# A change to a kernel

A Trainium2 kernel in raw Bass. Each change is traced through the code before it is run; then its result is given, and at the end why.

## The inputs

From the reference program:

~~~python
kernel_name = 'mk_gnn_resnorm_d2_gnn_r8_e5a633'
~~~

The reference program's inputs, by name, type and shape:

~~~text
x: float32 [6250, 256]
src: int32 [100000]
dst: int32 [100000]
L0_gnn_weight: float32 [512, 256]
L0_gnn_bias: float32 [256]
L1_gnn_W_gc: float32 [256, 256]
L1_gnn_b_gc: float32 [256]
L1_gnn_W_res: float32 [256, 256]
L1_gnn_b_res: float32 [256]
L1_gnn_Wg: float32 [256, 64]
L1_gnn_bg: float32 [64]
L1_gnn_w1: float32 [64, 256, 512]
L1_gnn_b1: float32 [64, 512]
L1_gnn_w2: float32 [64, 512, 256]
L1_gnn_b2: float32 [64, 256]
L1_gnn_gamma: float32 [256]
L1_gnn_beta: float32 [256]
~~~

## The kernel

This version passes the check below. Parts that the changes do not touch are left out, as marked.

~~~python
from contextlib import ExitStack
import concourse.bass as bass
from concourse import mybir
F32 = mybir.dt.float32
BF16 = mybir.dt.bfloat16
I32 = mybir.dt.int32
I16 = mybir.dt.int16
U8 = mybir.dt.uint8
F16 = mybir.dt.float16
U32 = mybir.dt.uint32
ALU = mybir.AluOpType
ACT = mybir.ActivationFunctionType
AX = mybir.AxisListType.X
P = 128
QUAD = 4
ROW = QUAD * P
WIN = 128
SUB = 32
GROUP = 8
WINS = GROUP // QUAD
# ... lines 21 to 23 left out
TABS = 3
PANEL_TILES = ((8, 9), (4, 21), (2, 74))
GROUP_PANELS = ((1, 1, 6),) * 9 + ((0, 2, 6), (0, 4, 4)) * 2
WINDOW = 4
# ... lines 28 to 33 left out
BANK_ROWS = 2
NORM_BANKS = 2
RING = 8
# ... lines 37 to 78 left out
def gnn_kernel(nc, x, src, dst, w0, bias0, w_gc, b_gc, w_res, b_res, w_gate, b_gate,
# ... lines 80 to 83 left out
    DC = D // P
    HC = H // P
    NT = -(-N // P)
    LAST = N - (NT - 1) * P
    NWIN = -(-EDGES // (2 * GROUP * P)) * 2 * WINS
    ET = QUAD * NWIN
    IT = ET // (2 * GROUP)
    assert IT == NT and NT % 2 == 1 and NT % SEVEN == 0 and D == 2 * P and NE <= P
    TD, groups = dense_plan()
    ST = (ET - TD) // GROUP
    ND = len(groups)
    assert ST * GROUP + TD == ET and WINDOW * (ND + 1) < ST and NT <= ST and ST % 2 == 0
    QROW0 = TD // QUAD
    CODES = SPAN * NT
# ... lines 98 to 100 left out
    units_at = [[] for _ in range(ST)]
    slices_at = [(0, 0, 0)] * ST
    for w, units in enumerate(groups):
        for u, unit in enumerate(units):
            units_at[WINDOW * w + u * WINDOW // len(units)].append((w,) + unit)
        for k in range(WINDOW):
            slices_at[WINDOW * (w + 1) + k] = (w, SLICES * k // WINDOW, SLICES * (k + 1) // WINDOW)
# ... lines 108 to 114 left out
    NU, NPAN = u, p
    panels_by = [PANELS * (w + 1) for w in range(ND)]
    assert NU * QUAD == TD and NPAN == PANELS * ND
    def panel_adds(st):
        w, k = st // WINDOW - 2, st % WINDOW
        return [(w, ADDS * k + j) for j in range(ADDS)] if 0 <= w < ND and ADDS * k < PANELS else []
    acc_sparse, acc_dense, acc_final = [], [], []
    a = 0
    for L in range(2):
        a += 1
        acc_sparse.append([])
        acc_dense.append([])
        for st in range(ST + 2):
# ... lines 128 to 131 left out
            if len(acc_dense[L]) == st // WINDOW - 2 and st % WINDOW == PANELS // ADDS - 1:
                acc_dense[L].append(a)
        acc_final.append(a)
    hist_first = [sum(WINS + len(units_at[k]) for k in range(st)) for st in range(ST)]
    HU = WINS * ST + NU
    FULL = EDGES // ROW
    REST = EDGES - FULL * ROW
    NG7 = NT // SEVEN
    CH = -(-NWIN // P)
    LASTROWS = NWIN - (CH - 1) * P
    ACCW = NT * P + WIN - 16
    assert ACCW >= N + WIN and ACCW >= NT * P
    ASSIGN = 2 * N
    YROWS = 2 * NT * P
    TURNS = -(-NT // 4)
    SLOTS = NE * CAP
    MAXBLK = NE + ASSIGN // P
    BL = -(-(MAXBLK + 8) // 8) * 8
    h_d = nc.dram_tensor("h_scratch", (NT * P, D), F32).ap()
    x2_d = nc.dram_tensor("x2_scratch", (NT * P, D), F32).ap()
    y_d = nc.dram_tensor("y_scratch", (YROWS, D), F32).ap()
    y01_d = nc.dram_tensor("y01_scratch", (NT * P, D), F32).ap()
    slot_d = nc.dram_tensor("slot_scratch", (SLOTS + P, 1), I32).ap()
    with ExitStack() as ctx:
        def sb(name, shape, dt):
            return ctx.enter_context(nc.sbuf_tensor(name, shape, dt))
        def sem(name):
            return ctx.enter_context(nc.semaphore(name))
        acc = sb("acc", [P, DC, ACCW], F32)
        X = sb("X", [P, NT, D], F32)
        Y = sb("Y", [P, NT, D], F32)
        idx_t = sb("idx_t", [P, ET], I32)
        rel_t = sb("rel_t", [P, ET - TD], BF16)
        code_t = sb("code_t", [P, TD], F32)
        codes3 = sb("codes", [P, 3, CODES], BF16)
        iota_code = sb("iota_code", [P, CODES], F16)
        far_t = sb("far_t", [P, ET], I16)
        lohi_t = sb("lohi_t", [P, 4, ET], U8)
        win_row = sb("win_row", [1, NWIN - QROW0 + NPAN], I32)
        gath = sb("gath", [P, 2, GROUP, D], F32)
        sums_work = sb("sums_work", [P, 2 * GROUP * WIN], F32)
        oh_lo = sb("oh_lo", [P, TABS, 2, 4, P], BF16)
        oh_hi = sb("oh_hi", [P, TABS, 2, 4, NT], BF16)
        xT = sb("xT", [P, DC, P], F32)
        w0_s = sb("w0_s", [P, 2 * DC, D], F32)
# ... lines 177 to 190 stand in the diff
        shift_at = sb("shift_at", [P, NWIN - QROW0], F32)
        part_col = sb("part_col", [P, 1], F32)
        ones_f = sb("ones_f", [P, P], F32)
# ... lines 194 to 202 stand in the diff
        codes = [codes3[:, k, :] for k in range(3)] + [
            w0_s[:, DC:2 * DC, :].rearrange("p c n -> p (c n)")[:, 0:CODES // 2].bitcast(BF16)]
        RC = len(codes)
        cols = CH * ROW
        srcI, dstI = (yflat[:, k * cols:(k + 1) * cols].bitcast(I32) for k in range(2))
        srcF, dstF = (yflat[:, k * cols:(k + 1) * cols] for k in range(2, 4))
        srcT, dstT, relT, maskT, hiT, tmpT, srcN, dstN = (
            yflat[:, 4 * cols + k * ET:4 * cols + (k + 1) * ET] for k in range(8))
        rows = yflat[0:1, 4 * cols + 8 * ET:]
        at_row = [0]
        def row_of(n):
            at_row[0] += n
            return rows[:, at_row[0] - n:at_row[0]]
        tile_min, row_min = row_of(ET), row_of(NWIN)
        pair_min, two_min = row_of(PANEL_TILES[0][1]), row_of(PANEL_TILES[2][1])
        base_row = row_of(ET)
        off_row = tile_min[:, TD:ET]
        assert 4 * cols + 8 * ET + at_row[0] <= NT * D
        wmin = small[:, 0:QUAD * CH]
        onehot = sums_work[:, 0:2 * GROUP * SUB].rearrange("p (b k w) -> p b k w", b=2, k=GROUP)
        at_work = 2 * GROUP * SUB
        part_s = sums_work[:, at_work:at_work + 2 * WINS * D].rearrange("p (b q d) -> p b q d", b=2, q=WINS)
        at_work += 2 * WINS * D
        shift_s = sums_work[:, at_work:at_work + 2 * WINS * WIN].rearrange("p (b q w) -> p b q w", b=2, q=WINS)
        assert at_work + 2 * WINS * WIN <= 2 * GROUP * WIN
        gflat = gath[:, :, :, :].rearrange("p a k d -> p (a k d)")
        aflat = acc[:, :, :].rearrange("p c n -> p (c n)")
        at = [0]
        def carve(flat, n, pattern=None, dt=F32, **dims):
            a = flat[:, at[0]:at[0] + n]
            at[0] += n
            if dt is not F32:
                a = a.bitcast(dt)
            return a.rearrange(pattern, **dims) if pattern else a
        sums_s = carve(gflat, 2 * D, "p (b c n) -> p b c n", b=2, c=DC)
        blk_e, blk_s, blk_new = (gflat[0:1, 2 * D + k * BL:2 * D + (k + 1) * BL].bitcast(I32) for k in range(3))
        assert 3 * BL <= 2 * D + 2 * D
        x2_s = carve(gflat, 2 * D, "p (b d) -> p b d", b=2)
        junk = carve(gflat, 2 * D, "p (b d) -> p b d", b=2)
        stats = carve(gflat, 6 * NT, "p (t s) -> p t s", s=6)
        row_t = carve(gflat, 8 * NT, "p (k t) -> p k t", k=8)
        SS, RN, SUM, DIFF, VAR, RSTD, NMR, T0 = range(8)
        assert at[0] <= 2 * GROUP * D
# ... lines 246 to 251 left out
        assert at[0] <= 2 * GROUP * D - PAIR
        slot_flat = [sums_work[:, GROUP * WIN * h:GROUP * WIN * (h + 1)] for h in range(2)] + [
            w0_s[:, :, :].rearrange("p c n -> p (c n)"), gflat[:, 2 * GROUP * D - PAIR:2 * GROUP * D]]
# ... lines 255 to 262 left out
        both = carve(gflat, G * NE // 2, "p (t e) -> p t e", t=G, dt=BF16)
        before = carve(gflat, NE // 2, dt=BF16)
# ... lines 265 to 270 left out
        pick = oh_lo[:, :, :, :, :].rearrange("p a s t n -> p (a s t n)").bitcast(F32)[:, 0:2 * G * NE] \
# ... lines 272 to 283 left out
        assert at[0] <= 2 * GROUP * D
# ... lines 285 to 304 left out
        at[0] = GROUP * D
# ... lines 306 to 341 left out
        hist_ready = sem("hist_ready")
        hist_done = sem("hist_done")
        acc_step = sem("acc_step")
        gath_full = [sem(f"gath_full{k}") for k in range(2 * GROUP)]
# ... lines 346 to 442 left out
        def bcast(vec, n=P):
            return vec.rearrange("(a n) -> a n", a=1).to_broadcast([n, vec.shape[0]])
        def load_w2(eng, e, b, cond=None):
            eng.dma_start(w2_s[:, b, :, :], w2[ds(e, 1), :, :].rearrange(
                "a (c p) d -> p (a c) d", p=P), cond=cond).then_inc(w2_full[b], 16)
            eng.dma_start(b2_s[:, b, :], b2[ds(e, 1), :].to_broadcast([P, D]), cond=cond
# ... lines 449 to 575 left out
        def _(pool):
# ... lines 577 to 582 left out
            pool.iota(iota_lo[:, :], pattern=[[1, P]], base=0, channel_multiplier=0,
                      allow_small_or_imprecise_dtypes=True).then_inc(const_set, 1)
            pool.iota(iota_code[:, :], pattern=[[1, CODES]], base=0, channel_multiplier=0,
# ... lines 586 to 595 left out
            def layer(L, table):
                for t in range(ET - TD):
                    half, k = t // GROUP % 2, t % GROUP
                    if k % 2 == 0:
                        wait_count(pool, pairs_done, ((ET - TD) * L + t) // 2 - GROUP + 1)
# ... lines 601 to 603 left out
                    ).then_inc(gath_full[half * GROUP + k], 16)
            def far_gathers(L, table):
                pool.wait_ge(acc_step, acc_final[L])
# ... lines 607 to 618 left out
            def stage(_, tiles):
                for i in tiles:
                    pool.tensor_tensor(X[:, ds(i, 1), :], X[:, ds(i, 1), :], bias_s[:, :].unsqueeze(1), ALU.add
# ... lines 622 to 685 left out
        def _(act):
# ... lines 687 to 711 left out
            def keep_part(L, st):
                g = ST * L + st
                act.wait_ge(pairs_done, GROUP // 2 * (g + 1))
# ... lines 715 to 717 left out
            def clear_sums(cols):
                n = cols.stop - cols.start if isinstance(cols, slice) else 2 * P
                return act.activation(acc[:, :, cols], small[:, 12:13].unsqueeze(2).to_broadcast([P, DC, n]), ACT.Copy)
            act.wait_ge(fill_set, 2)
            clear_sums(slice(0, ACCW)).then_inc(acc_step, 1)
            for st in range(ST):
                if st < NT:
                    act.dma_start(y_d[2 * P * st:2 * P * (st + 1), :].rearrange("(p r) d -> p r d", p=P),
                                  zero_s[:, :].unsqueeze(1).to_broadcast([P, 2, D])).then_inc(y_cleared, 16)
# ... lines 727 to 735 left out
            act.activation(rdeg[:, RS_IN, :], rdeg[:, R_IN, :], ACT.Sqrt)
            act.activation(rdeg[:, RS_OUT, :], rdeg[:, TMP, :], ACT.Sqrt).then_inc(sqrt_done, 1)
# ... lines 738 to 742 left out
            def square(_, tiles):
# ... lines 744 to 752 left out
                else:
                    clear_sums(slice(P * tiles[0], ACCW)).then_inc(acc_step, 1)
# ... lines 755 to 772 left out
            for st in range(ST):
# ... lines 774 to 804 left out
            for i in range(NT):
                last = act.activation(X[:, i, :], X[:, i, :], ACT.Copy, scale=rdeg[:, SQ_OUT, i:i + 1])
# ... lines 807 to 846 left out
            def norm_rows(g):
                act.wait_ge(norm_known, g + 1)
                for i, n in norm_groups[g]:
                    bank = banks[i // BANK_ROWS % RING]
                    for k in range(n):
                        last = act.activation(X[:, i + k, :], bank[:, k * D:(k + 1) * D], ACT.Identity,
# ... lines 853 to 866 left out
        def _(pe):
# ... lines 868 to 875 left out
                                        ident[0:m, 0:m])
                last.then_inc(tabs_turned, 1)
            pe.wait_ge(tabs_made, 3)
            for c in range(CH):
                for h in range(QUAD):
                    last = pe.transpose(banks[c][0:1, h * P:(h + 1) * P], wmin[:, QUAD * c + h:QUAD * c + h + 1],
                                        ident[:, :])
            last.then_inc(wmin_turned, 1)
            pe.wait_ge(base_made, 1)
            pe.matmul(banks[2][:, 0:512], ones_f[0:1, :], base_row[:, 0:512], start=True, stop=True)
            pe.matmul(banks[3][:, 0:ET - 512], ones_f[0:1, :], base_row[:, 512:ET], start=True, stop=True
                      ).then_inc(base_spread, 1)
            pe.matmul(banks[0][:, 0:ET - TD], ones_f[0:1, :], off_row, start=True, stop=True
                      ).then_inc(base_spread, 1)
            pe.wait_ge(tabs_made, 4)
            pe.matmul(banks[1][0:1, 0:1], small[:, 9:10], ones_f[:, 0:1], start=True, stop=True
                      ).then_inc(flag_summed, 1)
            pe.wait_ge(win_set, 1)
            pe.wait_ge(tabs_done, 2 * CH)
            pe.wait_ge(weights_in, 3 * 16)
            def sums(L, st):
                g = ST * L + st
                half = st % 2
                pe.wait_ge(onehot_ready, g + 1)
                wait_count(pe, part_ready, g)
                for k in range(GROUP):
                    q, t = k // QUAD, k % QUAD
                    pe.wait_ge(gath_full[half * GROUP + k], 16 * (g // 2 + 1))
                    last = pe.matmul(PARTB[SUB * t:SUB * (t + 1), q * D:(q + 1) * D], onehot[:, half, k, :],
                                     gath[:, half, k, :], start=True, stop=True)
                    if k % 2 == 1:
                        last.then_inc(pairs_done, 1)
            def shift(L, st):
                g = ST * L + st
                pe.wait_ge(shift_ready, g + 1)
                pe.wait_ge(part_ready, g + 1)
                if st > 0:
                    pe.wait_ge(acc_step, acc_sparse[L][st - 1])
                for q in range(WINS):
                    for c in range(DC):
                        last = pe.matmul(SHIFTB[:, (q * DC + c) * WIN:(q * DC + c + 1) * WIN],
# ... lines 917 to 929 stand in the diff
                for j in range(max(a, lo), min(b, hi)):
                    c, h = j // NT, j % NT
                    if j == 0:
                        pe.wait_ge(evac_done, 2 * (NPAN * L + panels_by[w]))
                        if w > 1:
                            pe.wait_ge(acc_step, acc_dense[L][w - 2])
                        if L == 0 and w == 0:
# ... lines 937 to 943 stand in the diff
                _, offset, tiles, first, last_part = part
                for k in range(tiles):
                    t = offset + k
                    pe.wait_ge(code_ready, n + t + 1)
                    halves_free = [max(2 * p + h + 1 - len(BB[L]), 2 * NPAN * L) for h in range(2)]
                    if k == 0 and first:
                        wait_count(pe, evac_done, halves_free[0])
                    start, stop = first and k == 0, last_part and k == tiles - 1
                    code = codes[(n + t) % RC]
                    (a0, a1), (b0, b1) = HALVES
                    pe.matmul(half_bank(L, p, 0)[:, 0:SPAN * (a1 - a0)], oh_lo[:, e % TABS, 0, t, :], code[:, SPAN * a0:SPAN * a1],
                              start=start, stop=stop)
                    if k == 0 and first:
                        wait_count(pe, evac_done, halves_free[1])
                    pe.matmul(half_bank(L, p, 1)[:, 0:SPAN * (b1 - b0)], oh_lo[:, e % TABS, 0, t, :], code[:, SPAN * b0:SPAN * b1],
                              start=start, stop=stop).then_inc(code_done, 1)
            def turn_x(L, i):
                if L == 0 and i % SEVEN == 0:
                    pe.wait_ge(x_in[i // SEVEN], 32 if i == NT - SEVEN else 16)
                wait_count(pe, prep_done, NT * L + i)
                for c in range(DC):
                    last = pe.transpose(TB[:, c * P:(c + 1) * P], X[:, i, c * P:(c + 1) * P], ident[:, :])
                last.then_inc(x_turned, 1)
            def prep(L, i):
                pe.wait_ge(xT_ready, NT * L + i + 1)
                for c in range(DC):
                    last = pe.matmul(MB[:, 0:D], xT[:, c, :], w0_s[:, c, :], start=(c == 0), stop=(c == DC - 1))
                last.then_inc(prep_mm, 1)
            def step(L, st):
# ... lines 973 to 979 stand in the diff
                lo, hi = slices_at[st][1:]
                chunks = 1 + sum(len(unit[2]) for unit in units_at[st])
                k = 1
                dense(L, st, lo, lo + (hi - lo) // chunks)
                if st > 0:
                    shift(L, st - 1)
                for _, _, unit_parts in units_at[st]:
                    pe.wait_ge(hist_ready, e + 1)
                    for part in unit_parts:
                        build(L, n, p, e, part)
                        p += part[4]
# ... lines 991 to 1004 stand in the diff
            for st in range(ST):
                step(0, st)
            shift(0, ST - 1)
            def far_sums(L):
                pe.wait_ge(acc_step, acc_final[L])
                beyond = pe.value_load(flag_s[0:1, 0:1], min_val=0, max_val=ET * P)
                with pe.If(beyond > 0):
                    with pe.Fori(0, ET) as t:
                        spaced_wait(pe, far_gath[L], 16 * (t + 1))
                        with pe.Fori(0, NFAR) as w:
                            pe.wait_ge(far_ready[L], NFAR * t + w + 1)
                            for c in range(DC):
                                last = pe.matmul(FARB[c][:, 0:FARW], far_rows[:, c * P:(c + 1) * P], far_onehot,
                                                 start=True, stop=True)
                            last.then_inc(far_mm[L], 1)
            def product(L, w, c0):
                def body(pair, tiles):
                    for b, i in enumerate(tiles):
                        pe.wait_ge(sums_staged[b], L * ((NT + 1 - b) // 2) + pair + 1)
                        wait_count(pe, x2_ready if L else sums_used, i - 1)
                        for c in range(DC):
                            last = pe.matmul(banks[b][:, 0:D], sums_s[:, b, c, :], w[:, c0 + c, :],
                                             start=(c == 0), stop=(c == DC - 1))
                        last.then_inc(sums_mm, 1)
                return body
            far_sums(0)
            pe.wait_ge(sums_final, 1)
            pe.wait_ge(weights0b_in, 16)
            in_pairs(pe, NT, product(0, w0_s, DC))
            pe.wait_ge(acc_step, acc_final[0] + 1)
            pe.wait_ge(sums_used, NT)
            pe.wait_ge(weights1_in, 16)
            pe.wait_ge(h_by_dve, BY_DVE * NG7)
            pe.wait_ge(h_by_act, (SEVEN - BY_DVE) * NG7)
            for st in range(ST):
                step(1, st)
            shift(1, ST - 1)
            far_sums(1)
            pe.wait_ge(sums_final, 2)
            pe.wait_ge(route_const, 10)
            pe.wait_ge(weights1_in, 32)
# ... lines 1046 to 1062 left out
            def ranks(g, half):
# ... lines 1064 to 1066 left out
                pe.matmul(o, ones_b, before.unsqueeze(1).to_broadcast([P, G, NE]), start=True, stop=False)
                for t in range(G - 1):
                    pe.matmul(o[:, t + 1:G, :], ones_b, both[:, t:t + 1, :].to_broadcast([P, G - 1 - t, NE]),
# ... lines 1070 to 1170 left out
        def _(dve):
            steps = [0]
            def link(ins):
                steps[0] += 1
                ins.then_inc(dve_step, 1)
                dve.wait_ge(dve_step, steps[0])
# ... lines 1177 to 1204 left out
            for mins, m in ((pair_min, 8), (b_min, 4), (c_min, 2)):
                n = mins.shape[1]
                last = v.tensor_copy(base_row[:, at_tile:at_tile + m * n].rearrange("p (q h) -> p q h", h=m),
                                     mins.unsqueeze(2).to_broadcast([1, n, m]))
                at_tile += m * n
            link(v.tensor_copy(base_row[:, TD:ET], tile_min[:, TD:ET]))
            last = v.tensor_tensor(off_row.rearrange("p (q h) -> p q h", h=QUAD),
                                   off_row.rearrange("p (q h) -> p q h", h=QUAD),
                                   q_min.unsqueeze(2).to_broadcast([1, NWIN - QROW0, QUAD]), ALU.subtract)
            link(last)
            dve.sem_inc(base_made, 1)
            at_win = 0
            for mins in (q_min, pair_min, b_min, c_min):
                n = mins.shape[1]
                last = v.tensor_copy(win_row[:, at_win:at_win + n], mins)
                at_win += n
            dve.wait_ge(tabs_done, 2 * CH)
            v.tensor_copy(srcN.bitcast(I32), srcT)
            link(v.tensor_copy(dstN.bitcast(I32), dstT))
            dve.wait_ge(base_spread, 2)
            for j in range(QUAD):
                at = slice(SUB * j, SUB * (j + 1))
                v.tensor_scalar(shift_at[at, :], banks[0][at, 0:ET - TD].rearrange("p (q h) -> p h q", h=QUAD)[:, j, :],
                                part_col[at, 0:1], float(-SUB * j), ALU.add, ALU.add)
            v.tensor_tensor(relT[:, 0:512], dstT[:, 0:512], banks[2][:, 0:512], ALU.subtract)
            link(v.tensor_tensor(relT[:, 512:ET], dstT[:, 512:ET], banks[3][:, 0:ET - 512], ALU.subtract))
            v.tensor_scalar(hiT.bitcast(I32), srcN.bitcast(I32), 7, None, ALU.arith_shift_right)
            v.tensor_copy(rel_t[:, :], relT[:, TD:ET])
            v.tensor_scalar(maskT[:, 0:TD], relT[:, 0:TD], float(SPAN), None, ALU.is_ge)
            link(v.tensor_tensor(tmpT[:, TD:ET], relT[:, TD:ET], banks[0][:, 0:ET - TD], ALU.add))
            link(v.tensor_scalar(tmpT[:, TD:ET], tmpT[:, TD:ET], float(WIN), None, ALU.is_ge))
            link(v.scalar_tensor_tensor(maskT[:, TD:ET], relT[:, TD:ET], float(SUB), tmpT[:, TD:ET],
                                        ALU.is_ge, ALU.max))
            link(v.tensor_copy(tmpT[:, 0:TD], hiT[:, 0:TD].bitcast(I32)))
            link(v.scalar_tensor_tensor(code_t[:, :], tmpT[:, 0:TD], float(SPAN), relT[:, 0:TD], ALU.mult, ALU.add))
            link(v.scalar_tensor_tensor(code_t[:, :], maskT[:, 0:TD], float(PAD), code_t[:, :], ALU.mult, ALU.add))
            v.scalar_tensor_tensor(relT, dstT, 1.0, maskT, ALU.add, ALU.mult)
            link(v.scalar_tensor_tensor(tmpT, dstT, float(N), maskT, ALU.is_lt, ALU.mult))
            v.tensor_scalar(far_t[:, :], relT, -1.0, None, ALU.add)
            link(v.tensor_reduce(small[:, 9:10], tmpT, AX, ALU.add))
            dve.sem_inc(tabs_made, 1)
            v.tensor_copy(lohi_t[:, 1, :], hiT.bitcast(I32))
            link(v.tensor_scalar(srcN.bitcast(I32), srcN.bitcast(I32), P - 1, None, ALU.bitwise_and))
            v.tensor_copy(lohi_t[:, 0, :], srcN.bitcast(I32))
            link(v.tensor_scalar(hiT.bitcast(I32), dstN.bitcast(I32), 7, None, ALU.arith_shift_right))
            v.tensor_copy(lohi_t[:, 3, :], hiT.bitcast(I32))
# ... lines 1251 to 1256 stand in the diff
            dve.wait_ge(const_set, 6)
            def one_hots(L, st):
# ... lines 1259 to 1266 stand in the diff
                g = ST * L + st
                wait_count(dve, shift_done, g - 1)
                for q in range(WINS):
                    last = v.tensor_scalar(shift_s[:, st % 2, q, :], iota_code[:, 0:WIN],
                                           shift_at[:, WINS * st + q:WINS * st + q + 1], None, ALU.is_equal)
                last.then_inc(shift_ready, 1)
# ... lines 1273 to 1279 stand in the diff
                            ALU.is_equal)
                last.then_inc(hist_ready, 1)
            def src_one_hots(u, t):
                e = HU + u
                if u < TABS:
                    dve.wait_ge(hist_done, HU)
                else:
                    dve.wait_ge(code_done, TD + QUAD * (u - TABS + 1))
                v.tensor_tensor(oh_lo[:, e % TABS, 0, :, :], iota_lo[:, :].unsqueeze(1).to_broadcast([P, QUAD, P]),
                                lohi_t[:, 0, t:t + QUAD].unsqueeze(2).to_broadcast([P, QUAD, P]), ALU.is_equal
                                ).then_inc(hist_ready, 1)
            def code_one_hots(L, u, t):
                for k in range(QUAD):
                    n = TD * L + QUAD * u + k
                    wait_count(dve, code_done, n + 1 - RC)
                    v.tensor_scalar(codes[n % RC], iota_code[:, :], code_t[:, t + k:t + k + 1], None, ALU.is_equal
                                    ).then_inc(code_ready, 1)
            added = [0]
            def add_windows(L, st):
                dve.wait_ge(shift_done, ST * L + st + 1)
                first = [dve.value_load(win_row[0:1, WINS * st + q:WINS * st + q + 1], min_val=0, max_val=N - 1)
                         for q in range(WINS)]
                for q in range(WINS):
                    dve.wait_ge(acc_step, added[0])
                    a = acc[:, :, bass.ds(first[q], WIN)]
                    v.tensor_tensor(a, a, SHIFTB[:, q * DC * WIN:(q + 1) * DC * WIN].rearrange(
                        "p (c w) -> p c w", c=DC), ALU.add).then_inc(acc_step, 1)
                    added[0] += 1
            def panel_row(t):
                at_row = NWIN - QROW0
                for m, n in PANEL_TILES:
                    if t < m * n:
                        return at_row + t // m
                    t -= m * n
                    at_row += n
# ... lines 1315 to 1321 stand in the diff
                    dve.wait_ge(dense_done, ND * L + w + 1)
                    dve.wait_ge(acc_step, added[0])
                    a = acc[:, :, bass.ds(at_dst, SPAN)]
                    v.tensor_tensor(a, a, DB[w % 2][:, 0:DC * P].rearrange("p (c n) -> p c n", c=DC)
                                    [:, :, SPAN * slot:SPAN * (slot + 1)], ALU.add).then_inc(acc_step, 1)
                    added[0] += 1
            def step0(st):
                e = hist_first[st]
                u = first_unit[st]
                if st > 1:
                    add_windows(0, st - 2)
                degree_one_hots(e, TD + GROUP * st)
                for _, t, _ in units_at[st][0:1]:
                    code_one_hots(0, u, t)
                one_hots(0, st)
                for _, t, _ in units_at[st][0:1]:
                    degree_one_hots(e + 1, t)
                shifts(0, st)
                add_panels(0, st)
                for _, t, _ in units_at[st][1:]:
                    code_one_hots(0, u + 1, t)
                    degree_one_hots(e + 2, t)
                degree_one_hots(e + 1 + len(units_at[st]), TD + GROUP * st + QUAD)
            added[0] += 1
            for st in range(ST):
                step0(st)
            add_windows(0, ST - 2)
            add_windows(0, ST - 1)
            def far_windows(L):
                dve.wait_ge(acc_step, acc_final[L])
                beyond = dve.value_load(flag_s[0:1, 0:1], min_val=0, max_val=ET * P)
                with dve.If(beyond > 0):
                    dve.wait_ge(far_const, L + 1)
                    with dve.Fori(0, ET) as t:
                        v.tensor_copy(far_idx, idx_t[:, bass.ds(t, 1)])
                        v.tensor_copy(far_dst, far_t[:, bass.ds(t, 1)]).then_inc(far_step[L], 1)
                        spaced_wait(dve, far_step[L], (NFAR + 1) * t + 1)
                        dve.sem_inc(far_taken[L], 1)
                        with dve.Fori(0, NFAR) as w:
                            v.tensor_scalar(far_onehot, iota_far, far_dst, None, ALU.is_equal
                                            ).then_inc(far_ready[L], 1)
                            dve.wait_ge(far_mm[L], NFAR * t + w + 1)
                            v.tensor_scalar(far_dst, far_dst, float(-FARW), None, ALU.add)
                            for c in range(DC):
                                a = acc[:, c, bass.ds(FARW * w, FARW)]
                                last = v.tensor_tensor(a, a, FARB[c][:, 0:FARW], ALU.add)
                            last.then_inc(far_step[L], 1)
# ... lines 1369 to 1377 stand in the diff
            dve.wait_ge(y_back, 16 * SEVEN)
            def combine(_, tiles):
                for b, i in enumerate(tiles):
                    dve.wait_ge(sums_mm, i + 1)
                    yi = Y[:, ds(i, 1), :].rearrange("p a d -> p (a d)")
                    v.scalar_tensor_tensor(yi, banks[b][:, 0:D], rdeg[:, R_IN, ds(i, 1)], yi, ALU.mult, ALU.add
                                           ).then_inc(sums_used, 1)
            def residual(tiles):
                for b, i in enumerate(tiles):
                    spaced_wait(dve, x_biased, i + 1)
                    xi = X[:, ds(i, 1), :].rearrange("p a d -> p (a d)")
                    v.scalar_tensor_tensor(xi, Y[:, ds(i, 1), :].rearrange("p a d -> p (a d)"),
                                           row_t[:, RN, ds(i, 1)], xi, ALU.mult, ALU.add).then_inc(raw_ready, 1)
                for b, i in enumerate(tiles):
                    spaced_wait(dve, raw_ready, i + 1)
                    v.bn_stats(stats[:, ds(i, 1), :].rearrange("p a s -> p (a s)"),
                               X[:, ds(i, 1), :].rearrange("p a d -> p (a d)")).then_inc(stats_done, 1)
            def norms(s, n):
                spaced_wait(dve, norms_done, s + 1)
                rn = row_t[:, RN, ds(2 * G * s, n)]
                v.reciprocal(rn, rn).then_inc(norms_ready, 1)
                spaced_wait(dve, norms_ready, s + 1)
            def combine_and_finish(s, groups):
                n = G * len(groups)
                for q in range(0, n, 2):
                    combine(q, [2 * G * s + t for t in (q, q + 1) if t < n])
                    if not (isinstance(s, int) and s == 0):
                        if q == 0:
                            norms(s - 1, 2 * G)
                        residual([2 * G * (s - 1) + q, 2 * G * (s - 1) + q + 1])
            in_pairs(dve, NG7, combine_and_finish)
            left = NG7 // 2
            for i in range(2 * G * (left - 1) + G + 1, 2 * G * left, 2):
                residual([i, i + 1])
            norms(left, G)
            residual(list(range(2 * G * left, NT)))
            dve.wait_ge(stats_done, NT)
            def row_norm(roots):
                me, ve, mo, vo = (stats[:, :, k] for k in (1, 2, 4, 5))
                v.tensor_tensor(row_t[:, SUM, :], me, mo, ALU.add)
                v.tensor_tensor(row_t[:, VAR, :], ve, vo, ALU.add)
                link(v.tensor_tensor(row_t[:, DIFF, :], me, mo, ALU.subtract))
                link(v.tensor_tensor(row_t[:, DIFF, :], row_t[:, DIFF, :], row_t[:, DIFF, :], ALU.mult))
                link(v.scalar_tensor_tensor(row_t[:, VAR, :], row_t[:, DIFF, :], D / 4.0, row_t[:, VAR, :],
                                            ALU.mult, ALU.add))
                link(v.tensor_scalar(row_t[:, VAR, :], row_t[:, VAR, :], 1.0 / D, LN_EPS, ALU.mult, ALU.add))
# ... lines 1424 to 1429 left out
            v.tensor_tensor(row_t[:, RSTD, :], row_t[:, RSTD, :], rdeg[:, RS_OUT, :], ALU.mult)
            v.tensor_tensor(row_t[:, NMR, :], row_t[:, NMR, :], rdeg[:, RS_OUT, :], ALU.mult)
            link(v.reciprocal(rdeg[:, SQ_OUT, :], rdeg[:, RS_OUT, :]))
            dve.sem_inc(scales_made, 1)
            def norm_x(_, tiles):
                for i in tiles[:BY_DVE]:
                    xi = X[:, ds(i, 1), :].rearrange("p a d -> p (a d)")
                    v.tensor_scalar(xi, xi, row_t[:, RSTD, ds(i, 1)], row_t[:, NMR, ds(i, 1)], ALU.mult, ALU.add
# ... lines 1438 to 1440 left out
            link(v.tensor_tensor(bias_s[:, :], bias_s[:, :], bias2_s[:, :], ALU.add))
            def add_bias(i):
                dve.wait_ge(prep_mm, NT + i + 1)
                dve.wait_ge(ys_stored, 16 * (NT + i))
                v.scalar_tensor_tensor(ys[:, :], MB[:, 0:D], rdeg[:, SQ_OUT, i:i + 1], bias_s[:, :], ALU.mult, ALU.add
# ... lines 1446 to 1465 left out
            for st in range(ST):
                step1(st)
            add_windows(1, ST - 2)
            add_windows(1, ST - 1)
# ... lines 1470 to 1473 left out
            def make_x2(tiles):
                for b, i in enumerate(tiles):
# ... lines 1476 to 1478 left out
                    v.scalar_tensor_tensor(x2_s[:, b, :], banks[b][:, 0:D], rdeg[:, RS_IN, ds(i, 1)],
                                           Y[:, ds(i, 1), :].rearrange("p a d -> p (a d)"), ALU.mult, ALU.add
# ... lines 1481 to 1484 left out
            def choose(g, half):
                dve.wait_ge(logit_mm, G * (g + 1))
                step(g, 1, v.tensor_tensor(
                    logit, banks[4 + half][:, 0:G * NE].rearrange("p (t e) -> p t e", t=G),
                    bg_s[:, :].unsqueeze(1).to_broadcast([P, G, NE]), ALU.add), spaced=True)
# ... lines 1490 to 1495 left out
            def mark(g):
                step(g, 4, v.tensor_copy(top2f.rearrange("p (t k) -> p t k", k=2), top8i[:, :, 0:2]))
                step(g, 5, v.tensor_tensor(pick.rearrange("p t k e -> p (t k) e"),
                                           iota_e.unsqueeze(1).to_broadcast([P, 2 * G, NE]),
                                           top2f.unsqueeze(2).to_broadcast([P, 2 * G, NE]), ALU.is_equal))
                v.tensor_copy(vals_t[:, ds(G * g, G), :], top8[:, :, 0:2])
                if isinstance(g, int) and g == NG7 - 1:
                    v.tensor_tensor(both[:, 0:G - 1, :], pick[:, 0:G - 1, 0, :], pick[:, 0:G - 1, 1, :], ALU.add)
                    step(g, 6, v.memset(both[:, G - 1, :], 0.0))
                    step(g, 7, v.tensor_tensor(both[0:LAST, G - 1, :], pick[0:LAST, G - 1, 0, :],
                                               pick[0:LAST, G - 1, 1, :], ALU.add))
                else:
                    dve.sem_inc(route_step, 1)
                    step(g, 7, v.tensor_tensor(both, pick[:, :, 0, :], pick[:, :, 1, :], ALU.add))
                dve.sem_inc(both_ready, 1)
            def place(s, g, half):
# ... lines 1512 to 1516 left out
                step(g, 9, v.tensor_reduce(rank, prod.rearrange("p t k e -> p (t k) e"), AX, ALU.add))
                v.tensor_reduce(both_sum, both.rearrange("p t e -> p e t"), AX, ALU.add)
                v.scalar_tensor_tensor(slotf, top2f, float(CAP), rank, ALU.mult, ALU.add)
                step(g, 10, v.tensor_scalar(overf, rank, float(CAP), float(OVER), ALU.is_ge, ALU.mult))
                step(g, 11, v.tensor_tensor(before, before, both_sum, ALU.add))
                spaced_wait(dve, slots_stored[half], 32 * G * s)
                v.tensor_copy(ids_s[:, half, :, :], ids_t[:, ds(G * g, G), :]).then_inc(route_step, 1)
                step(g, 13, v.tensor_tensor(slot_s[:, half, :, :].rearrange("p t k -> p (t k)"), slotf, overf,
                                            ALU.add))
# ... lines 1526 to 1552 left out
            link(v.tensor_scalar(cnt[0:NE, 0:1], banks[4][0:NE, 0:1], float(CAP), float(P - 1), ALU.min, ALU.add))
# ... lines 1554 to 1568 left out
            link(v.scalar_tensor_tensor(blk_row[0:1, 2, :], blk_row[0:1, 1, :], float(P), blk_row[0:1, 0, :],
                                        ALU.mult, ALU.add))
# ... lines 1571 to 1577 left out
            link(v.tensor_scalar(cnt[0:1, 4:5], banks[2][0:1, 0:1], 3.0, 1.0, ALU.max, ALU.add))
# ... lines 1579 to 1582 left out
            link(v.tensor_scalar(vals_t[:, :, 0:1], vals_t[:, :, 1:2], 1.0, None, ALU.add))
# ... lines 1584 to 1586 left out
            def row_ids(blk, n_before, b):
# ... lines 1588 to 1592 left out
                v.tensor_tensor(tmp_s[:, 1:2], bids_all[:, ds(blk, 1)], tmp_s[:, 0:1], ALU.add).then_inc(gid_step, 1)
# ... lines 1594 to 1604 left out
            def blocks(j):
                for b in range(2):
# ... lines 1607 to 1613 left out
                    v.tensor_tensor(yo_s[:, b, :], banks[6 + b][:, 0:D], b2_s[:, b, :], ALU.add
# ... lines 1615 to 1624 left out
            def add_experts(u):
                i, n = pair_units[u]
                dve.wait_ge(y_full[u % PAIR_SLOTS], 32 * (u // PAIR_SLOTS + 1))
                for k, before_it, done in ((0, None, ya_added), (1, ya_added, yb_added)):
                    for t in range(n):
# ... lines 1630 to 1632 left out
                        v.scalar_tensor_tensor(yi, y01_s[u % PAIR_SLOTS][:, k, t, :], vals_t[:, i + t, k:k + 1],
                                               yi, ALU.mult, ALU.add).then_inc(done, 1)
# ... lines 1635 to 1651 left out
            link(v.tensor_scalar(root_c, col_stat[:, :, 1], BN_EPS, None, ALU.add))
# ... lines 1653 to 1706 left out
~~~

## The check

Each version is built for the chip and then run in the instruction-level simulator with its race detector on. The run must end, and the outputs must be finite and agree with the reference within bounds. A version can fail by a data race, a semaphore race, a deadlock, NaN or inf, wrong values, a read of memory that it has not written, or a refusal by the build. The simulator fills memory that was never written with NaN and refuses most reads of bytes that still belong to an earlier tile.

## Change 1, to the kernel above

~~~diff
--- before.py
+++ after.py
@@ -177,14 +177,14 @@
         wg_s = sb("wg_s", [P, DC, NE], F32)
         ident = sb("ident", [P, P], F32)
         iota_lo = sb("iota_lo", [P, P], BF16)
-        iota_hi = iota_code[:, 0:NT]
         bias_s = sb("bias_s", [P, D], F32)
         bias2_s = sb("bias2_s", [P, D], F32)
         ys = bias2_s
         zero_s = bias_s
         bg_s = sb("bg_s", [P, NE], F32)
         rdeg = sb("rdeg", [P, 6, NT], F32)
-        DEG_IN, DEG_OUT, R_IN, RS_IN, RS_OUT, TMP = range(6)
+        DEG_OUT, DEG_IN, R_IN, RS_IN, RS_OUT, TMP = range(6)
+        deg_both = rdeg[:, DEG_OUT:DEG_IN + 1, :]
         SQ_OUT = TMP
         flag_s = sb("flag_s", [1, 1], I32)
         small = sb("small", [P, 16], F32)
@@ -194,9 +194,11 @@
         blk_n = sb("blk_n", [1, 1], I32)
         banks = [ctx.enter_context(nc.psum_tensor(f"bank{i}", [P, 512], F32)) for i in range(8)]
         PARTB, SHIFTB = banks[0], banks[1]
-        HISTB = [banks[2][:, NT * k:NT * (k + 1)] for k in range(2)]
+        row_lo = banks[2][:, 0:P]
+        row_hi, row_sub = row_lo[:, 0:NT], row_lo[:, 0:SUB]
         TB, MB = banks[3][:, 0:D], banks[3][:, D:2 * D]
         DB = banks[4:6]
+        HISTB = [bank[:, DC * P:DC * P + 2 * NT].rearrange("p (s n) -> p s n", s=2) for bank in DB]
         BB = [[banks[k] for k in ks] for ks in ((6, 7), (6, 7, 2))]
         yflat = Y[:, :, :].rearrange("p t d -> p (t d)")
         panel = yflat.rearrange("p (b h n) -> p b h n", b=2, h=NT)
@@ -917,13 +919,15 @@
                                          part_s[:, st % 2, q, c * P:(c + 1) * P], shift_s[:, st % 2, q, :],
                                          start=True, stop=True)
                 last.then_inc(shift_done, 1)
-            def degrees(e):
-                b = e % TABS
+            def degrees(e, st):
+                b, k = e % TABS, (st // WINDOW + 1) % 2
+                opens = st % WINDOW == 0 and e == hist_first[st]
+                if opens and st >= 3 * WINDOW:
+                    pe.wait_ge(acc_step, acc_dense[0][st // WINDOW - 3])
                 for t in range(QUAD):
                     for s in range(2):
-                        last = pe.matmul(HISTB[s], oh_lo[:, b, s, t, :], oh_hi[:, b, s, t, :],
-                                         start=(e + s + t == 0), stop=(e == HU - 1 and t == QUAD - 1),
-                                         skip_group_check=True)
+                        last = pe.matmul(HISTB[k][:, s, :], oh_lo[:, b, s, t, :], oh_hi[:, b, s, t, :],
+                                         start=(opens and s + t == 0), stop=(t == QUAD - 1), skip_group_check=True)
                 last.then_inc(hist_done, 1)
             def dense(L, st, a, b):
                 w, lo, hi = slices_at[st]
@@ -937,7 +941,8 @@
                             for k in range(SEVEN):
                                 pe.wait_ge(x_in[k], 16 if k < SEVEN - 1 else 32)
                     last = pe.matmul(DB[w % 2][:, c * P:(c + 1) * P], X[:, h, c * P:(c + 1) * P], panel[:, w % 2, h, :],
-                                     start=(h == 0), stop=(h == NT - 1))
+                                     start=(L == 1 and h == 0), stop=(h == NT - 1),
+                                     skip_group_check=True)
                     if j == SLICES - 1:
                         last.then_inc(dense_done, 1)
             def build(L, n, p, e, part):
@@ -973,7 +978,7 @@
                 e = hist_first[st] if L == 0 else HU + first_unit[st]
                 if L == 0:
                     pe.wait_ge(hist_ready, e + 1)
-                    degrees(e)
+                    degrees(e, st)
                     e += 1
                 n = TD * L + QUAD * first_unit[st]
                 p = NPAN * L + first_panel[st]
@@ -991,14 +996,14 @@
                         dense(L, st, lo + (hi - lo) * k // chunks, lo + (hi - lo) * (k + 1) // chunks)
                         k += 1
                     if L == 0:
-                        degrees(e)
+                        degrees(e, st)
                     n += QUAD
                     e += 1
                 if st < NT:
                     turn_x(L, st)
                 if L == 0:
                     pe.wait_ge(hist_ready, e + 1)
-                    degrees(e)
+                    degrees(e, st)
                 sums(L, st)
                 if st < NT:
                     prep(L, st)
@@ -1251,6 +1256,7 @@
             link(v.tensor_scalar(dstN.bitcast(I32), dstN.bitcast(I32), P - 1, None, ALU.bitwise_and))
             link(v.tensor_copy(lohi_t[:, 2, :], dstN.bitcast(I32)))
             dve.wait_ge(flag_summed, 1)
+            v.tensor_copy(row_lo, iota_lo[:, :])
             link(v.tensor_copy(flag_s[:, :], banks[1][0:1, 0:1]))
             dve.sem_inc(win_set, 1)
             dve.wait_ge(weights_in, 3 * 16)
@@ -1259,8 +1265,9 @@
                 g = ST * L + st
                 if g >= 2:
                     dve.wait_ge(pairs_done, GROUP // 2 * (g - 1))
+                ascending = iota_code[:, 0:SUB] if L else row_sub
                 v.tensor_tensor(onehot[:, st % 2, :, :],
-                                iota_code[:, 0:SUB].unsqueeze(1).to_broadcast([P, GROUP, SUB]),
+                                ascending.unsqueeze(1).to_broadcast([P, GROUP, SUB]),
                                 rel_t[:, GROUP * st:GROUP * (st + 1)].unsqueeze(2)
                                 .to_broadcast([P, GROUP, SUB]), ALU.is_equal).then_inc(onehot_ready, 1)
             def shifts(L, st):
@@ -1273,7 +1280,7 @@
             def degree_one_hots(e, t):
                 wait_count(dve, hist_done, e - TABS + 1)
                 for s in range(2):
-                    for o, io, w, part in ((oh_lo, iota_lo[:, :], P, 0), (oh_hi, iota_hi, NT, 1)):
+                    for o, io, w, part in ((oh_lo, row_lo, P, 0), (oh_hi, row_hi, NT, 1)):
                         last = v.tensor_tensor(
                             o[:, e % TABS, s, :, :], io.unsqueeze(1).to_broadcast([P, QUAD, w]),
                             lohi_t[:, 2 * s + part, t:t + QUAD].unsqueeze(2).to_broadcast([P, QUAD, w]),
@@ -1315,7 +1322,15 @@
             def first_tile(w, slot):
                 return [t + part[1] for t, unit_parts in groups[w] for part in unit_parts
                         if part[0] == slot and part[3]][0]
+            def add_degrees(st):
+                dve.wait_ge(hist_done, hist_first[st] if st < ST else HU)
+                hist = HISTB[(st // WINDOW) % 2]
+                if st == WINDOW:
+                    return v.tensor_copy(deg_both, hist)
+                return v.tensor_tensor(deg_both, deg_both, hist, ALU.add)
             def add_panels(L, st):
+                if L == 0 and st % WINDOW == 0 and st > 0:
+                    add_degrees(st)
                 rows = [panel_row(first_tile(w, slot)) for w, slot in panel_adds(st)]
                 first = [dve.value_load(win_row[0:1, r:r + 1], min_val=0, max_val=N - 1) for r in rows]
                 for (w, slot), at_dst in zip(panel_adds(st), first):
@@ -1369,9 +1384,8 @@
                             spaced_wait(dve, far_step[L], (NFAR + 1) * t + w + 2)
                 dve.sem_inc(sums_final, 1)
             far_windows(0)
-            dve.wait_ge(hist_done, HU)
-            v.tensor_scalar(rdeg[:, DEG_IN, :], HISTB[1], 1.0, None, ALU.max)
-            link(v.tensor_scalar(rdeg[:, DEG_OUT, :], HISTB[0], 1.0, None, ALU.max))
+            link(add_degrees(ST))
+            link(v.tensor_scalar(deg_both, deg_both, 1.0, None, ALU.max))
             v.reciprocal(rdeg[:, R_IN, :], rdeg[:, DEG_IN, :])
             link(v.reciprocal(rdeg[:, TMP, :], rdeg[:, DEG_OUT, :]))
             dve.sem_inc(deg_ready, 1)
~~~

### Trace

1. Hunks in order.
   - Declarations: `iota_hi` goes. `DEG_OUT, DEG_IN` become rows 0 and 1 of `rdeg`, and `deg_both` spans them.
   - `row_lo`, `row_hi` and `row_sub` are views of bank 2. `HISTB` moves to columns 256 onward of banks 4 and 5.
   - `degrees(e, st)`: picks bank k, starts once per window, adds an `acc_step` wait.
   - `dense`: starts only in L == 1, `skip_group_check=True`.
   - Two call sites pass `st`, and so does the third.
   - DVE setup: a copy of `iota_lo` into `row_lo`, after `flag_summed`.
   - `one_hots` and `degree_one_hots` read bank 2 in L = 0.
   - `add_degrees`: new `hist_done` wait, then bank 4 or 5 into `deg_both`.
   - Tail: `link(add_degrees(ST))` and one max over both rows.

2. Sizes. Panel tiles are 8·9 + 4·21 + 2·74 = 304 = TD, and ND = 13. ET = 16·NT. The matmul into `banks[0][:, 0:ET - TD]` needs ET - TD ≤ 512, and 56 < ST is asserted. NT odd and divisible by 7 gives NT = 49, ET = 784, ST = 60, NU = 76, HU = 196. HISTB covers columns 256..353, inside the 512 of one bank. Dense uses columns 0..255, so the two are disjoint.

3. Does a window's histogram share the bank that its dense product uses? `slices_at` puts group w in window W = w + 1, on DB[w % 2] = DB[(W + 1) % 2]. `k = (st // WINDOW + 1) % 2` is the same bank. At st = 4 both use bank 4; at st = 8 both bank 5; at st = 52 (w = 12) both bank 4.

4. Do dense products lose their first overwrite? At st = 4 the first `degrees` has `opens`, and its t = 0, s = 0 matmul has start=True. It precedes `dense` in `step`. PSUM rules of the Trainium skill say such a matmul clears the bits of the entire 2 KiB bank over the quadrants written. Its output has 128 partitions, so all four quadrants are cleared. The s = 1 histogram, and each dense column half at h = 0, then overwrite; later h values add. No second start occurs within the window. Window 14 has no dense slices and opens bank 5 at st = 56. The arithmetic holds.

5. Is `add_degrees` reading the right bank, complete? At st = 4 it waits for `hist_first[4]` and reads HISTB[1], bank 5, where window 0 accumulated. At st = 8 it reads bank 4, window 1. At the end it reads HISTB[15 % 2], bank 5, window 14, after HU = 196. Every dense slice of step st - 1 is issued before that step's last `degrees`, since the chunks end at hi there. Matmuls complete in program order, so PE has also finished its dense writes in that bank.

6. Can PE reopen a bank under a DVE read? At st = 12 PE opens bank 4, last read by `add_degrees(8)` and the panel adds of w = 0. It waits for `acc_dense[0][0]`, whose DVE adds follow `add_degrees(8)` in the strict FIFO queue. At st = 56 the index is 11, valid among 13. At st = 8 no wait is added for bank 5, read by `add_degrees(4)`. PE does wait `hist_ready` for hist_first[8] + 1, incremented by a later DVE instruction. That closes it.

7. Could the new waits close a cycle? PE at st = 12 needs DVE's window 2 panel adds. Those need dense_done 1 from window 1, shift 9 from PE step 10, and older counts only. DVE at step 8 waits for degrees through PE step 7, whose one-hots and shift tables DVE has issued already. `shift(0, 6)` in PE step 7 wants acc_sparse[0][5], added in DVE step 7. No cycle appears in the printed waits.

8. Read after write on `deg_both`: the copy at st = 4 and the add at st = 8 have many DVE instructions between them. `add_windows` in between waits on `acc_step` from DVE additions later than the copy. The final add is linked before the max, and the max before the reciprocals. s = 0 is source and lands in DEG_OUT, s = 1 in DEG_IN, matching the removed lines.

9. Operands of `row_lo`. The copy writes fp32 to PSUM, which VectorE may do. The comparisons take one PSUM input and one SBUF input, legal. Values 0..127 cover P, 49 and 32. DVE's reads of bank 2 for `relT` precede the overwrite under `link`. In L = 0 BB is banks 6 and 7; in L = 1 bank 2 becomes a panel bank, when `one_hots` uses `iota_code` again. FARB's banks are left out. The last histogram now waits in bank 5 through `far_windows(0)`, which could matter only if beyond > 0.

10. Who orders the read in `v.tensor_copy(row_lo, iota_lo[:, :])`? `iota_lo` is written by Pool: `pool.iota(iota_lo...).then_inc(const_set, 1)`. The covering wait printed on DVE is `dve.wait_ge(const_set, 6)`, after `dve.wait_ge(weights_in, 3 * 16)`, both later than the new copy. Every earlier printed DVE use of an iota table stands behind that wait; the copy now runs ahead of it.

11. Does anything before the copy imply the iota? `flag_summed` comes from a PE matmul on `small` and `ones_f`; `tabs_done`, `base_spread` and `tabs_made` carry no printed tie to `iota_lo`. DVE reads `part_col` earlier, so an unprinted wait for some constants may exist in the omitted setup, perhaps with a count below 6. If it reaches `iota_lo`'s increment the edge exists; the line is left out. A wait satisfied by an earlier Pool increment would not cover a later iota. Engines are unsynchronized without a semaphore.

12. The link after the copy, through the following `flag_s` copy, orders DVE's own reads of `row_lo`, but not Pool's write of `iota_lo`.

13. Weighing. The bank sharing, bit clearing, window waits and final sum all close. The exposed place is the copy of `iota_lo` ahead of `const_set, 6`: on the printed lines nothing orders Pool's write with this DVE read, and it would be met in setup before any later doubt. A hidden earlier wait could still cover it, so the forecast of a data race is held with limited confidence.

Verdict before the run: it fails with a data race (chance of passing: 48 in 100).

### Result

The version passed the check. It also gave the right result on a Trainium2 chip.

## Why change 1 passed

A near version failed with a data race:

~~~text
PsumBankConflict: PSUM bank conflict (core 0): PE WRITE(bank2) and the earlier DVE READ(bank2) both use PSUM bank 2, partitions 0-31, and nothing orders them: the earlier instruction is DVE instruction #62 and engine PE is only synchronized with DVE instructions through #53.
Prior Instruction I-18928 : DVE TensorTensor out=[dt.bfloat16@oh_hi_set+588:[[1176, 128], [1, 196]]] in=[dt.float32@bank2_set+98:[[512, 128], [0, 4], [1, 49]], dt.uint8@lohi_t_set+2352:[[3136, 128], [1, 4], [0, 49]]] op=AluOpType.is_equal  update:S[hist_ready]++1
[cut]
~~~

From that version to this one (the hunks that bear on the fault; 5 others are left out):

~~~diff
--- before.py
+++ after.py
@@ -194,10 +195,9 @@
         banks = [ctx.enter_context(nc.psum_tensor(f"bank{i}", [P, 512], F32)) for i in range(8)]
         PARTB, SHIFTB = banks[0], banks[1]
-        HISTB = [banks[2][:, NT * k:NT * (k + 1)] for k in range(2)]
-        row_lo = banks[2][:, 2 * NT:2 * NT + P]
-        row_hi = row_lo[:, 0:NT]
-        row_sub = row_lo[:, 0:SUB]
+        row_lo = banks[2][:, 0:P]
+        row_hi, row_sub = row_lo[:, 0:NT], row_lo[:, 0:SUB]
         TB, MB = banks[3][:, 0:D], banks[3][:, D:2 * D]
         DB = banks[4:6]
+        HISTB = [bank[:, DC * P:DC * P + 2 * NT].rearrange("p (s n) -> p s n", s=2) for bank in DB]
         BB = [[banks[k] for k in ks] for ks in ((6, 7), (6, 7, 2))]
         yflat = Y[:, :, :].rearrange("p t d -> p (t d)")
@@ -920,11 +920,13 @@
                                          start=True, stop=True)
                 last.then_inc(shift_done, 1)
-            def degrees(e):
-                b = e % TABS
+            def degrees(e, st):
+                b, k = e % TABS, (st // WINDOW + 1) % 2
+                opens = st % WINDOW == 0 and e == hist_first[st]
+                if opens and st >= 3 * WINDOW:
+                    pe.wait_ge(acc_step, acc_dense[0][st // WINDOW - 3])
                 for t in range(QUAD):
                     for s in range(2):
-                        last = pe.matmul(HISTB[s], oh_lo[:, b, s, t, :], oh_hi[:, b, s, t, :],
-                                         start=(e + s + t == 0), stop=(e == HU - 1 and t == QUAD - 1),
-                                         skip_group_check=True)
+                        last = pe.matmul(HISTB[k][:, s, :], oh_lo[:, b, s, t, :], oh_hi[:, b, s, t, :],
+                                         start=(opens and s + t == 0), stop=(t == QUAD - 1), skip_group_check=True)
                 last.then_inc(hist_done, 1)
             def dense(L, st, a, b):
@@ -940,5 +942,6 @@
                                 pe.wait_ge(x_in[k], 16 if k < SEVEN - 1 else 32)
                     last = pe.matmul(DB[w % 2][:, c * P:(c + 1) * P], X[:, h, c * P:(c + 1) * P], panel[:, w % 2, h, :],
-                                     start=(h == 0), stop=(h == NT - 1))
+                                     start=(L == 1 and h == 0), stop=(h == NT - 1),
+                                     skip_group_check=True)
                     if j == SLICES - 1:
                         last.then_inc(dense_done, 1)
@@ -1320,5 +1323,13 @@
                 return [t + part[1] for t, unit_parts in groups[w] for part in unit_parts
                         if part[0] == slot and part[3]][0]
+            def add_degrees(st):
+                dve.wait_ge(hist_done, hist_first[st] if st < ST else HU)
+                hist = HISTB[(st // WINDOW) % 2]
+                if st == WINDOW:
+                    return v.tensor_copy(deg_both, hist)
+                return v.tensor_tensor(deg_both, deg_both, hist, ALU.add)
             def add_panels(L, st):
+                if L == 0 and st % WINDOW == 0 and st > 0:
+                    add_degrees(st)
                 rows = [panel_row(first_tile(w, slot)) for w, slot in panel_adds(st)]
                 first = [dve.value_load(win_row[0:1, r:r + 1], min_val=0, max_val=N - 1) for r in rows]
~~~

The riskiest new access is DVE's repeated reading of iota values from bank 2 while PE runs. The near version kept `HISTB` in bank 2 beside `row_lo`. Its message names a `TensorTensor` reading `bank2_set+98`, which is `row_hi` at column 2·49, against an unordered PE write of bank 2. The PE instruction is not printed, but in that version `degrees` is the only printed PE writer of bank 2 in the L = 0 steps. The output at `oh_hi_set+588` is table 1, s = 1, so the read is the last one of `degree_one_hots(1, ...)`. It comes nine DVE instructions after the last one that PE is synchronized with, which fits `degrees(0)` having waited only for the first `hist_ready`.

The deciding rule is the PSUM page's and agrees with the message: two engines must not access one bank and quadrant together, even at disjoint columns.

Here `HISTB = [bank[:, DC * P:DC * P + 2 * NT]... for bank in DB]` takes the histogram out of bank 2. In the L = 0 steps the printed PE writes go to banks 0, 1 and 3 to 7. In L = 1 `one_hots` reads `iota_code`, and `pe.wait_ge(sums_final, 1)` stands before PE's printed reuse of bank 2; the banks of `FARB` are not shown.

Banks 4 and 5 alternate. At st = 8 DVE reads bank 4 while PE writes bank 5. At st = 12 PE reopens bank 4 only after `acc_dense[0][0]`, whose adds follow `add_degrees(8)`. One start per window clears the whole bank's bits, so dense at h = 0 overwrites and later slices add.

The trace in hindsight. The forecast was wrong. Steps 10 and 13 made a race out of `v.tensor_copy(row_lo, iota_lo[:, :])` because the printed `dve.wait_ge(const_set, 6)` comes later. They assumed that no earlier wait reaches the `iota_lo` increment, although step 11 had found a hint against it: DVE already uses `part_col` in the `shift_at` lines before that wait. Its writer and any wait for it are in omitted lines, so an earlier synchronization with the constants was possible, and a missing edge was never established. The exact ordering line is not printed; the run reported no race there.

Step 9 checked operand legality and, for PE's writes of bank 2, looked at the panel banks and noted that `FARB` is left out. It did not go through the other PE writes of the L = 0 steps, the histogram among them. The `HISTB` hunk answers that: the move to `DB` removes that writer. Steps 3 to 6 do close the alternation of banks 4 and 5 correctly.

To carry over. When a constant table moves into PSUM, list every access by another engine to that whole bank during the table's life, not only to its columns. A late printed wait on a constant semaphore does not show that earlier constant reads are unordered when setup lines are left out and other constants are already in use before it.
